# Two attention layers, gated experts and a final attention block

A Trainium2 kernel in raw Bass, and a series of changes to it. Each change is traced through the code, then its result is given.

The kernel runs eight phases one after another: `phase_mask`, `phase_tokens` for stages 0, 1 and 2 with `phase_attention` between them, `phase_experts` and `phase_last`. They hand data on through scratch tensors in DRAM. Inside most phases each engine has its own block and loops over the 8 batches, over 32 head groups or over the experts, often in pairs so that buffers such as `xin`, `cin` and `xo` alternate by parity. Semaphores order the engines: a producer usually adds 1 per instruction or 16 per transfer, and a consumer waits for a count computed from its loop index, such as the batch number `n`. After a phase its semaphores are cleared and `nc.all_engine_barrier()` holds all engines.

## The inputs

The reference program's inputs, by name, type and shape:

~~~text
x: float32 [8, 512, 256]
ctx_1024: float32 [8, 512, 256]
mask_Bx1xS2_bf1: bool [8, 1, 512]
L0_xattn_Wk: float32 [256, 256]
L0_xattn_bk: float32 [256]
L0_xattn_Wv: float32 [256, 256]
L0_xattn_bv: float32 [256]
L0_xattn_Wq: float32 [256, 256]
L0_xattn_bq: float32 [256]
L0_xattn_Wo: float32 [256, 256]
L0_xattn_bo: float32 [256]
L0_ffn_ln1_g: float32 [256]
L0_ffn_ln1_b: float32 [256]
L0_ffn_ln2_g: float32 [256]
L0_ffn_ln2_b: float32 [256]
L0_ffn_w_qkv: float32 [256, 768]
L0_ffn_w_o: float32 [256, 256]
L0_ffn_w_gate: float32 [256, 8]
L0_ffn_w1: float32 [8, 256, 1024]
L0_ffn_b1: float32 [8, 1024]
L0_ffn_w2: float32 [8, 1024, 256]
L0_ffn_b2: float32 [8, 256]
L1_xattn_Wq: float32 [256, 256]
L1_xattn_bq: float32 [256]
L1_xattn_Wk: float32 [256, 256]
L1_xattn_bk: float32 [256]
L1_xattn_Wv: float32 [256, 256]
L1_xattn_bv: float32 [256]
L1_ffn_w_gate: int32 [768, 256]
L1_ffn_w_up: int32 [768, 256]
L1_ffn_w_down: int32 [256, 768]
~~~

## The kernel

This version passes the check below. Parts that the changes do not touch are left out, as marked.

~~~python
import numpy as np
import concourse.bass as bass
from concourse import mybir
from contextlib import ExitStack
F32 = mybir.dt.float32
BF16 = mybir.dt.bfloat16
I32 = mybir.dt.int32
U8 = mybir.dt.uint8
ALU = mybir.AluOpType
ACT = mybir.ActivationFunctionType
AX = mybir.AxisListType
ds = bass.ds
P = 128
B, S, D = 8, 512, 256
TT = S // P
DC = D // P
H, HD = 16, 16
HP = 32
GH = 4
NG = H // GH
G_ALL = B * NG
EPS = 1e-5
NEG = -1e30
E_N, FF = 8, 1024
FC = FF // P
# ... lines 26 to 28 left out
NPART = 3
NTERM = 6
KM = NTERM * HD
K_MAX = KM + 1
K_EXP = KM + 1 + NPART
class Chain:
    def __init__(self, eng, sem):
        self.eng, self.sem, self.n = eng, sem, 0
# ... lines 37 to 40 left out
    def reset(self):
        self.eng.sem_clear(self.sem)
        self.n = 0
def by_pairs(eng, body):
    with eng.Fori(0, B // 2 - 1) as i:
        for par in range(2):
            body(i * 2 + par, par)
    for par in range(2):
        body(B - 2 + par, par)
def pair_index(n, par):
    return (n - par) // 2 if isinstance(n, int) else None
def inverse_deviations(pool, c, mv, rstd, var_ready, rstd_ready, times):
# ... lines 53 to 55 left out
    pool.wait_ge(own, 2)
    with pool.Fori(0, times) as k:
        pool.wait_ge(var_ready, k + 1)
        pool.tensor_tensor(var[:], mv[:, :, 1], eps[:], ALU.add).then_inc(own, 1)
        pool.wait_ge(own, k + 3)
        pool.tensor_tensor(rstd[:], var[:], power[:], ALU.pow).then_inc(rstd_ready, 1)
class Ctx:
    def __init__(self, nc, tag, stack):
        self.nc, self.tag, self.stack, self.sems = nc, tag, stack, []
    def sb(self, name, shape, dt=F32):
        return self.stack.enter_context(self.nc.sbuf_tensor(f"{self.tag}_{name}", shape, dt))
    def ps(self, name, shape, dt=F32):
        return self.stack.enter_context(self.nc.psum_tensor(f"{self.tag}_{name}", shape, dt))
    def sem(self, name):
        self.sems.append(self.stack.enter_context(self.nc.semaphore(f"{self.tag}_{name}")))
        return self.sems[-1]
def phase_tokens(nc, c, stage, w, scr):
    xin = [c.sb(f"xin{p}", [P, TT, D]) for p in range(2)]
    cin = [c.sb(f"cin{p}", [P, DC, S] if stage == 0 else [P, NG, S]) for p in range(2)]
    y = c.sb("y", [P, TT, D])
    y0 = [c.sb(f"y0{p}", [P, TT, D]) for p in range(2)]
    XS = 2 if stage == 1 else 1
    XL = 2 if stage == 2 else 1
    yT = c.sb("yT", [P, DC, S])
    stats = c.sb("stats", [P, TT, 6])
    mv = c.sb("mv", [P, TT, 2])
    rstd = c.sb("rstd", [P, TT])
    xo = [c.sb(f"xo{p}", [P, TT, D]) for p in range(2)]
    ident = c.sb("ident", [P, P])
    psT = c.ps("psT", [P, DC * S])
    psQ = [c.ps(f"psQ{k}", [P, S]) for k in range(2)]
    psV = [c.ps(f"psV{k}", [P, 512]) for k in range(2)]
    if stage < 2:
        full = c.sb("full", [P, 2, DC, S])
# ... lines 90 to 115 left out
    x_in = [c.sem(f"x_in{p}") for p in range(2)]
    c_in = [c.sem(f"c_in{p}") for p in range(2)]
    x_used, c_used = c.sem("x_used"), c.sem("c_used")
    y_ready, tr_ps, yT_ready = c.sem("y_ready"), c.sem("tr_ps"), c.sem("yT_ready")
    q_ps, q_free, v_ps, v_free = c.sem("q_ps"), c.sem("q_free"), c.sem("v_ps"), c.sem("v_free")
    full_ready, split_done = c.sem("full_ready"), c.sem("split_done")
    v_ready = c.sem("v_ready")
    qk_out = [c.sem(f"qk_out{p}") for p in range(2)]
    v_out = [c.sem(f"v_out{p}") for p in range(2)]
    x_out = [c.sem(f"x_out{p}") for p in range(2)]
    xo_ready, gates_ready, logit_ready, exp_ready = (
        c.sem("xo_ready"), c.sem("gates_ready"), c.sem("logit_ready"), c.sem("exp_ready"))
    yT_used = c.sem("yT_used")
    y0_ready = c.sem("y0_ready")
    var_ready, rstd_ready = c.sem("var_ready"), c.sem("rstd_ready")
    c.half_power = (c.sb("power", [P, TT]), c.sb("var", [P, TT]), c.sb("eps", [P, TT]), c.sem("pool_own"))
    NORMS = 2 if stage == 1 else 1
    dve_own, act_own = c.sem("dve_own"), c.sem("act_own")
    QK = 4
    VU = {0: TT, 1: 2 * TT, 2: 2 * TT}[stage]
    QKD = 2 * DC * NPART
# ... lines 137 to 150 left out
    with nc.Block() as block:
        @block.sync
        def _(sp):
            for tile, src in consts:
                sp.dma_start(tile[:], src).then_inc(const_in, 16)
            def load(n, par):
                sp.wait_ge(x_used, n + 1)
                sp.dma_start(xin[par][:], scr["x_src"][ds(n, 1)].rearrange("o (t p) d -> p (o t) d", p=P)
                             ).then_inc(x_in[par], 16)
                if stage == 2:
                    sp.dma_start(y0[par][:], scr["y_src"][ds(n, 1)].rearrange("o (t p) d -> p (o t) d", p=P)
                                 ).then_inc(x_in[par], 16)
                sp.wait_ge(c_used, n + 1)
                if stage == 0:
                    src = scr["c_src"][ds(n, 1)].rearrange("o (c p) s -> p (o c) s", p=P)
                else:
                    src = scr["c_src"][ds(n * NG, NG)].rearrange("g p s -> p g s")
                sp.dma_start(cin[par][:], src).then_inc(c_in[par], 16)
            def store(n, par):
                if stage > 0:
                    sp.wait_ge(xo_ready, n + 1)
                    sp.dma_start(scr["x_dst"][ds(n, 1)].rearrange("o (t p) d -> p (o t) d", p=P), xo[par][:]
                                 ).then_inc(x_out[par], 16)
                if stage == 1:
                    sp.wait_ge(y0_ready, n + 1)
                    sp.dma_start(scr["y_dst"][ds(n, 1)].rearrange("o (t p) d -> p (o t) d", p=P), y0[par][:]
                                 ).then_inc(x_out[par], 16)
                if stage == 2:
                    sp.wait_ge(yT_ready, n * DC + DC)
                    sp.dma_start(scr["xfT"][ds(n, 1)].rearrange("o (c p) s -> p (o c) s", p=P), yT[:]
                                 ).then_inc(v_out[par], 16)
                    sp.wait_ge(gates_ready, n + 1)
                    sp.dma_start(scr["gates"][ds(n, 1)].rearrange("o p t e -> p (o t) e"), gate[par][:]
                                 ).then_inc(qk_out[par], 16)
                    return
                for k in range(2):
                    sp.wait_ge(split_done, n * 2 + k + 1)
                    for blk in range(DC):
                        at = 0
                        for r in range(NPART):
# ... lines 191 to 193 left out
                            sp.dma_start(scr["qk"][ds(n * DC + blk, 1), k, at:at + m].rearrange("o t p s -> p (o t) s"),
                                         src).then_inc(qk_out[par], 16)
                            at += m
                sp.wait_ge(v_ready, n + 1)
# ... lines 198 to 201 left out
            load(0, 0)
            def body(n, par):
                if not (isinstance(n, int) and n == B - 1):
                    load(n + 1, 1 - par)
                store(n, par)
            by_pairs(sp, body)
            for par in range(2):
                if stage < 2:
                    sp.wait_ge(qk_out[par], 16 * QKD * (B // 2))
                else:
                    sp.wait_ge(qk_out[par], 16 * (B // 2))
                sp.wait_ge(v_out[par], 16 * (B // 2))
                if stage > 0:
                    sp.wait_ge(x_out[par], 16 * XS * (B // 2))
        @block.gpsimd
        def _(pool):
            pool.memset(ident[:], 0.0).then_inc(set_done, 1)
            pool.wait_ge(set_done, 1)
            pool.affine_select(out=ident[:], in_=ident[:], compare_op=ALU.not_equal, fill=1.0, base=0,
                               pattern=[[-1, P]], channel_multiplier=1).then_inc(set_done, 1)
            pool.memset(ones[:], 1.0).then_inc(set_done, 1)
            if stage < 2:
                for p in range(2):
                    pool.memset(vaug[p][:], 0.0).then_inc(set_done, 1)
                pool.wait_ge(set_done, 5)
                for p in range(2):
                    pool.memset(vaug[p][:, :, :, HD:HD + 1], 1.0).then_inc(set_done, 1)
            else:
                pool.memset(lower[:], 0.0).then_inc(set_done, 1)
                pool.wait_ge(set_done, 4)
                pool.affine_select(out=lower[:], in_=lower[:], compare_op=ALU.is_ge, fill=1.0, base=0,
                                   pattern=[[-1, E_N], [1, E_N]], channel_multiplier=0).then_inc(set_done, 1)
            inverse_deviations(pool, c, mv, rstd, var_ready, rstd_ready, B * NORMS)
        n_set = 7 if stage < 2 else 5
        @block.vector
        def _(dve):
# ... lines 238 to 240 left out
            norms = [0]
            def norm(n, src, dst):
                for t in range(TT):
                    last = dve.bn_stats(stats[:, t, :], src[:, t, :])
                link(last)
                for t in range(TT):
                    last = dve.bn_aggr(mv[:, t, :], stats[:, t, :])
                last.then_inc(var_ready, 1)
                norms[0] += 1
                dve.wait_ge(rstd_ready, n * NORMS + norms[0])
                for t in range(TT):
                    last = dve.tensor_scalar(dst[:, t, :], src[:, t, :], mv[:, t, 0:1], rstd[:, t:t + 1],
                                             ALU.subtract, ALU.mult)
                return last
            def split(n, par, k):
                dve.wait_ge(full_ready, n * QK + DC * (k + 1))
                dve.wait_ge(split_done, n * 2 + k)
                a = parts[par]
                link(dve.tensor_tensor(rest[:], full[:, k], a[:, k, 0], ALU.subtract))
                link(dve.tensor_copy(a[:, k, 1], rest[:]))
                dve.tensor_tensor(a[:, k, 2], rest[:], a[:, k, 1], ALU.subtract).then_inc(split_done, 1)
            def values(n, par):
                dve.wait_ge(v_out[par], (n - par) * 8)
                for t in range(TT):
                    dve.wait_ge(v_ps, n * VU + (VU - TT) + t + 1)
                    src = psV[t % 2][:, 0:D].rearrange("p (h d) -> p h d", h=H)
                    dst = vaug[par][:, t, :, 0:HD]
                    if stage == 0:
                        last = dve.tensor_tensor(dst, src, bv[:].rearrange("p (h d) -> p h d", h=H), ALU.add)
                    else:
                        last = dve.tensor_copy(dst, src)
                    last.then_inc(v_free, 1)
                dve.drain().then_inc(v_ready, 1)
            def body(n, par):
                dve.wait_ge(x_in[par], (n - par) * (8 * XL) + 16 * XL)
                if stage > 0:
                    dve.wait_ge(x_out[par], (n - par) * (8 * XS))
                    for t in range(TT):
                        dve.wait_ge(v_ps, n * VU + t + 1)
                        last = dve.tensor_tensor(xo[par][:, t, :], psV[t % 2][:, 0:D],
                                                 (y0 if stage == 2 else xin)[par][:, t, :], ALU.add)
                        last.then_inc(v_free, 1)
                    dve.drain().then_inc(xo_ready if stage == 1 else v_ready, 1)
                    if stage == 1:
                        dve.sem_inc(x_used, 1)
                        link(norm(n, xo[par], y0[par]))
                        dve.sem_inc(y0_ready, 1)
                        src = y0[par]
                    else:
                        src = xo[par]
                else:
                    src = xin[par]
                dve.wait_ge(tr_ps, n)
                norm(n, src, y)
                dve.drain().then_inc(y_ready, 1)
                if stage == 0:
                    dve.sem_inc(x_used, 1)
                if stage == 2:
                    link(dve.tensor_tensor(xo[par][:], xo[par][:], xin[par][:], ALU.add))
                    dve.sem_inc(x_used, 1)
                    dve.sem_inc(xo_ready, 1)
                    experts(n, par)
                else:
                    dve.wait_ge(qk_out[par], (n - par) * (8 * QKD))
                    split(n, par, 0)
                    if stage == 0:
                        values(n, par)
                        split(n, par, 1)
                    else:
                        split(n, par, 1)
                        values(n, par)
                link.reset()
                norms[0] = 0
# ... lines 314 to 342 left out
        def _(act):
# ... lines 344 to 346 left out
            if stage == 0:
                link(act.mul(bq[:], bq[:], 0.25))
            def project(n, par, k, scale, bias):
                act.wait_ge(split_done, n * 2)
                for u in range(DC):
                    act.wait_ge(q_ps, n * QK + DC * k + u + 1)
# ... lines 353 to 362 left out
            def transposed(n, par):
# ... lines 364 to 367 left out
                else:
# ... lines 369 to 371 left out
                    for u in range(DC):
                        act.activation(yT[:, u, :], psT[:, u * S:(u + 1) * S], ACT.Identity,
                                       bias=lnb[:, u:u + 1], scale=lng[:, u:u + 1]).then_inc(yT_ready, 1)
            with act.Fori(0, B // 2) as i:
                for par in range(2):
# ... lines 377 to 390 left out
        def _(pe):
# ... lines 392 to 395 left out
            per_T = 1 if stage == 0 else DC
            def project(n, k, src, wt):
                for u in range(DC):
                    pe.wait_ge(q_free, n * QK + DC * k + u + 1)
                    for d in range(DC):
                        last = pe.matmul(psQ[u][:], wt[:, d, u * P:(u + 1) * P], src[:, d, :],
                                         start=d == 0, stop=d == DC - 1)
                    last.then_inc(q_ps, 1)
            def values(n, src):
                for t in range(TT):
                    pe.wait_ge(v_free, n * VU + (VU - TT) + t + 1)
# ... lines 407 to 409 left out
                    last.then_inc(v_ps, 1)
                return last
            def out_proj(n, par):
                for t in range(TT):
                    pe.wait_ge(v_free, n * VU + t + 1)
                    for g in range(NG):
                        last = pe.matmul(psV[t % 2][:, 0:D], cin[par][:, g, t * P:(t + 1) * P], wo[:, g, :],
                                         start=g == 0, stop=stage == 2 and g == NG - 1)
                    if stage == 1:
                        last = pe.matmul(psV[t % 2][:, 0:D], ones[:], bo[:], start=False, stop=True)
                    last.then_inc(v_ps, 1)
            with pe.Fori(0, B // 2) as i:
                for par in range(2):
                    n = i * 2 + par
                    pe.wait_ge(c_in[par], (n - par) * 8 + 16)
                    if stage == 0:
                        project(n, 0, cin[par], wk)
                        values(n, cin[par])
                        pe.drain().then_inc(c_used, 1)
                    else:
# ... lines 430 to 445 left out
                    else:
                        for t in range(TT):
                            pe.wait_ge(v_free, n * VU + TT + t + 1)
                            for d in range(DC):
                                last = pe.matmul(psV[t % 2][:, 0:E_N], yT[:, d, t * P:(t + 1) * P], wg[:, d, :],
                                                 start=d == 0, stop=d == DC - 1)
                            last.then_inc(v_ps, 1)
                    pe.drain().then_inc(yT_used, 1)
def half_of(x):
    return x // 2
def quarter_of(x):
    return x // 4
def phase_attention(nc, c, causal, scr):
    SLOTS = 8
    LA = 2
    U = GH * TT
    NP_BUF = 8
    K6 = [c.sb(f"K6_{s}", [K_EXP, GH, S], BF16) for s in range(SLOTS)]
    Q6 = [c.sb(f"Q6_{s}", [K_EXP, GH, S], BF16) for s in range(SLOTS)]
    V = [c.sb(f"V_{s}", [P, TT, GH * HP]) for s in range(SLOTS)]
    NM_BUF = 4
# ... lines 467 to 478 left out
    NS, NE = 2, 4
# ... lines 480 to 493 left out
    N_LOAD = 3 if causal else 4
# ... lines 495 to 504 left out
    with nc.Block() as block:
        @block.gpsimd
        def _(pool):
            pool.memset(identb[:], 0.0).then_inc(set_done, 1)
            pool.memset(sel[:], 0.0).then_inc(set_done, 1)
            pool.wait_ge(set_done, 2)
            pool.affine_select(out=identb[:], in_=identb[:], compare_op=ALU.not_equal, fill=1.0, base=0,
                               pattern=[[-1, P]], channel_multiplier=1).then_inc(set_done, 1)
            v = sel[:].rearrange("p (i m) -> p i m", i=GH)
            pool.affine_select(out=v, in_=v, compare_op=ALU.not_equal, fill=1.0, base=-HD,
                               pattern=[[-HP, GH], [0, HP]], channel_multiplier=1).then_inc(set_done, 1)
            if causal:
                pool.memset(cmq[:], 0.0).then_inc(set_done, 1)
                pool.memset(cmk[:], 0.0).then_inc(set_done, 1)
                pool.wait_ge(set_done, 6)
                pool.affine_select(out=cmq[:], in_=cmq[:], compare_op=ALU.is_ge, fill=NEG, base=0,
                                   pattern=[[-1, P]], channel_multiplier=1).then_inc(set_done, 1)
                pool.affine_select(out=cmk[:], in_=cmk[:], compare_op=ALU.is_ge, fill=NEG, base=0,
                                   pattern=[[1, P]], channel_multiplier=-1).then_inc(set_done, 1)
            pool.sem_inc(on_ready, 2)
            with pool.Fori(0, G_ALL // 2) as i:
                for s in range(2):
                    pool.wait_ge(rc_ready, i * 2 + (2 + s + 1))
                    pool.wait_ge(o_out[s], i * 16)
                    pool.tensor_tensor(on[s][:], oT[s][:], rc[s][:], ALU.mult).then_inc(on_ready, 1)
        @block.sync
        def _(sp):
            def load(G, s):
                if not (isinstance(G, int) and G < SLOTS):
                    sp.wait_ge(oT_ready, G - SLOTS + 1)
                g = s % NG
                blk, half = g // 2, g % 2
                row = (G - g) // 2 + blk if isinstance(G, int) else half_of(G - g) + blk
                for k, tile in ((0, K6[s]), (1, Q6[s])):
                    src = scr["qk"][ds(row, 1), k].rearrange("o t (d e h) n -> (o t d) e (h n)", d=HD, e=2)
                    sp.dma_start(tile[0:KM].rearrange("p h n -> p (h n)"), src[:, half, :]).then_inc(g_in[s], 16)
                b = (G - g) // NG if isinstance(G, int) else quarter_of(G - g)
                sp.dma_start(V[s][:], scr["v"][ds(b, 1), :, g * GH * HP:(g + 1) * GH * HP]
                             .rearrange("o (t p) c -> p (o t) c", p=P)).then_inc(g_in[s], 16)
                if not causal:
                    sp.dma_start(K6[s][KM:KM + 1, :, :],
                                 scr["mask"][ds(b, 1), :].unsqueeze(1).to_broadcast([1, GH, S])
                                 ).then_inc(g_in[s], 16)
            sp.wait_ge(rows_set, 1)
            for G in range(SLOTS):
                load(G, G)
            def maxima(G, s):
                sp.wait_ge(nrow_ready, G + 1)
                for r in range(NPART):
                    sp.dma_start(Q6[s][KM + 1 + r:KM + 2 + r, :, :],
                                 nrow[s % 2][r * GH:(r + 1) * GH, :]).then_inc(nrow_in[s % 2], 16)
            def result(G, s):
                sp.wait_ge(on_ready, 2 + G + 1)
                sp.dma_start(scr["o"][ds(G, 1)].rearrange("o p s -> p (o s)"), on[s % 2][:]
                             ).then_inc(o_out[s % 2], 16)
            maxima(0, 0)
            def step(G, s):
                if not last_of(G, 1):
                    maxima(G + 1, (s + 1) % SLOTS)
                if isinstance(G, int) and G == 0:
                    return
                result(G - 1, (s - 1) % SLOTS)
                if not last_of(G, SLOTS - 1):
                    load(G + SLOTS - 1, (s - 1) % SLOTS)
            steps(sp, 0, step)
            result(G_ALL - 1, (G_ALL - 1) % SLOTS)
            for k in range(2):
                sp.wait_ge(o_out[k], 16 * (G_ALL // 2))
        @block.tensor
        def _(pe):
# ... lines 575 to 607 left out
            def maxima(G, s):
                pe.wait_ge(nparts_ready, G + 1)
                pe.wait_ge(rc_ready, G)
                for t in range(TT):
                    last = pe.transpose(psMb[0:NPART * GH, t * P:(t + 1) * P], nparts[:, t, :], identb[:])
                last.then_inc(nT_ps, 1)
            def denominators(G, s):
                pe.wait_ge(oT_ready, G + 1)
                pe.wait_ge(nrow_ready, G + 3 if not last_of(G, 2) else G_ALL)
                if isinstance(G, int) and G > G_ALL - 3:
                    pe.wait_ge(rc_ready, 2 + G)
                pe.matmul(psM[:], sel[:], oT[s % 2][:], start=True, stop=True).then_inc(den_ps, 1)
            for G in range(LA):
                pe.wait_ge(g_in[G], 16 * N_LOAD)
# ... lines 622 to 655 left out
        def _(act):
            def evacuate(G, s):
                act.wait_ge(pv_done, G * U + U)
                act.wait_ge(on_ready, G + 1)
                act.copy(oT[s % 2][:], psO[:]).then_inc(oT_ready, 1)
            def step(G, s):
                for j in range(U):
                    t = j // GH
                    n = S - t * P if causal else S
                    act.wait_ge(e_ps, G * U + j + 1)
                    if not (isinstance(G, int) and G == 0 and j < NP_BUF):
                        act.wait_ge(pv_done, G * U + j + 1 - NP_BUF)
                    act.activation(prob[j % NP_BUF][:, 0:n], psE[j % NE][:, 0:n], ACT.Exp).then_inc(p_ready, 1)
                    if j == 1 and not (isinstance(G, int) and G == 0):
                        evacuate(G - 1, (s - 1) % SLOTS)
            steps(act, 0, step)
            evacuate(G_ALL - 1, (G_ALL - 1) % SLOTS)
        @block.vector
        def _(dve):
# ... lines 675 to 703 left out
            def divide(G, s):
                dve.wait_ge(den_ps, G + 1)
                dve.wait_ge(on_ready, G + 1)
                dve.reciprocal(rc[s % 2][:], psM[:]).then_inc(rc_ready, 1)
            for G in range(LA):
                for j in range(U):
# ... lines 710 to 728 left out
def phase_experts(nc, c, w, scr):
    NT = B * TT
# ... lines 731 to 744 left out
    LAG = 2
    def units(eng, body, per_expert=None):
        with eng.Fori(0, E_N // 2) as i:
            for ep in range(2):
# ... lines 749 to 753 left out
    with nc.Block() as block:
        @block.sync
        def _(sp):
            sp.sem_inc(w_used, 2)
            with sp.Fori(0, E_N // 2) as i:
                for ep in range(2):
                    e = i * 2 + ep
                    sp.wait_ge(w_used, e + 1)
                    sp.dma_start(w1[ep][:], scr["w1"][ds(e, 1)].rearrange("o (c p) f -> p (o c) f", p=P)
                                 ).then_inc(w_in[ep], 16)
                    sp.dma_start(w2[ep][:], scr["w2"][ds(e, 1)].rearrange("o (c p) d -> p (o c) d", p=P)
                                 ).then_inc(w_in[ep], 16)
                    sp.dma_start(b2[ep][:], scr["b2"][ds(e, 1), :]).then_inc(w_in[ep], 16)
                    sp.dma_start(b1[ep][:], scr["b1"][ds(e, 1)].rearrange("o p f -> p (o f)")).then_inc(w_in[ep], 16)
            sp.wait_ge(y_free, E_N * B * TT + TT)
            for b in range(B):
                sp.dma_start(scr["x2"][b].rearrange("(t p) d -> p t d", p=P), acc[:, b * TT:(b + 1) * TT, :]
                             ).then_inc(out_done, 16)
            sp.wait_ge(out_done, 16 * B)
        @block.gpsimd
        def _(pool):
            pool.memset(ones[:], 1.0).then_inc(ones_set, 1)
            for b in range(B):
                pool.dma_start(xf[:, :, b * S:(b + 1) * S], scr["xfT"][b].rearrange("(c p) s -> p c s", p=P)
                               ).then_inc(in_sb, 16)
                pool.dma_start(acc[:, b * TT:(b + 1) * TT, :], scr["base"][b].rearrange("(t p) d -> p t d", p=P)
                               ).then_inc(in_sb, 16)
                pool.dma_start(gates[:, b * TT:(b + 1) * TT, :], scr["gates"][b]).then_inc(in_sb, 16)
        n_in = 16 * 3 * B
        @block.tensor
        def _(pe):
            pe.wait_ge(in_sb, n_in)
            pe.wait_ge(ones_set, 1)
            pe.sem_inc(h_ready, 4)
            pe.sem_inc(y_free, TT)
            def body(W, e, ep, tb, q):
                pe.wait_ge(w_in[ep], (e - ep) * 32 + 64)
                def first(f):
                    pe.wait_ge(h_ready, W * FC + (f + 1))
                    for d in range(DC):
                        last = pe.matmul(psH[f % 4][:], w1[ep][:, d, f * P:(f + 1) * P], xf[:, d, ds(tb * S, S)],
                                         start=d == 0, stop=d == DC - 1)
                    last.then_inc(h_ps, 1)
                def second(f):
                    pe.wait_ge(h_ready, W * FC + (f + 1 + 4))
                    if f == 0:
                        pe.wait_ge(y_free, W * TT + TT)
                    for t in range(TT):
                        last = pe.matmul(psY[t][:, 0:D], hT[q][:, f, t * P:(t + 1) * P], w2[ep][:, f, :],
                                         start=f == 0, stop=False)
                        if f == FC - 1:
                            pe.matmul(psY[t][:, 0:D], ones[:], b2[ep][:], start=False, stop=True).then_inc(y_ps, 1)
                for f in range(FC):
                    first(f)
                    if f >= LAG:
                        second(f - LAG)
                for f in range(FC - LAG, FC):
                    second(f)
            with pe.Fori(0, E_N // 2) as i:
                for ep in range(2):
                    with pe.Fori(0, B // 2) as k:
                        for q in range(2):
                            body(i * (2 * B) + k * 2 + (ep * B + q), i * 2 + ep, ep, k * 2 + q, q)
                    pe.drain().then_inc(w_used, 1)
        @block.scalar
        def _(act):
            act.wait_ge(in_sb, n_in)
            def body(W, e, ep, tb, q):
                act.wait_ge(w_in[ep], (e - ep) * 32 + 64)
                for f in range(FC):
                    act.wait_ge(h_ps, W * FC + (f + 1))
                    act.activation(hT[q][:, f, :], psH[f % 4][:], ACT.Gelu_apprx_tanh,
                                   bias=b1[ep][:, f:f + 1]).then_inc(h_ready, 1)
            units(act, body)
        @block.vector
        def _(dve):
            dve.wait_ge(in_sb, n_in)
            def body(W, e, ep, tb, q):
                for t in range(TT):
                    dve.wait_ge(y_ps, W * TT + (t + 1))
                    row = acc[:, ds(tb * TT + t, 1), :].rearrange("p o d -> p (o d)")
                    g = gates[:, ds(tb * TT + t, 1), ds(e, 1)].rearrange("p o e -> p (o e)")
                    dve.scalar_tensor_tensor(out=row, in0=psY[t][:, 0:D], scalar=g, in1=row,
                                             op0=ALU.mult, op1=ALU.add).then_inc(y_free, 1)
            units(dve, body)
def phase_last(nc, c, w, scr):
# ... lines 840 to 871 left out
    NORMS = 2
    GU = 2 * DC + F2C
    UU = TT + F2C
    BU = 3 * TT
    TU = TT + 2
    consts = [(wi[0][:], w["gate"]), (wi[1][:], w["up"]), (wi[2][:], w["down"]), (wq[:], w["wq"]), (wk[:], w["wk"]),
              (wv[:], w["wv"]), (bq[:], w["bq"]), (bk[:], w["bk"]), (bv[:], w["bv"])]
    with nc.Block() as block:
        @block.sync
        def _(sp):
            for dst, src in consts:
                sp.dma_start(dst, src).then_inc(const_in, 16)
            sp.sem_inc(x_used, 2)
            sp.sem_inc(c_used, 2)
            def load(n, par):
                sp.wait_ge(x_used, n + 1)
                sp.dma_start(xin[par][:], scr["x2"][ds(n, 1)].rearrange("o (t p) d -> p (o t) d", p=P)
                             ).then_inc(x_in[par], 16)
                sp.wait_ge(c_used, n + 1)
                sp.dma_start(cin[par][:], scr["ctxT"][ds(n, 1)].rearrange("o (c p) s -> p (o c) s", p=P)
                             ).then_inc(c_in[par], 16)
            load(0, 0)
            def body(n, par):
                if not (isinstance(n, int) and n == B - 1):
                    load(n + 1, 1 - par)
                sp.wait_ge(xo_ready, n + 1)
                sp.dma_start(scr["out"][ds(n, 1)].rearrange("o (t p) d -> p (o t) d", p=P), xo[par][:]
                             ).then_inc(x_out[par], 16)
            by_pairs(sp, body)
            for par in range(2):
                sp.wait_ge(x_out[par], 16 * (B // 2))
        @block.gpsimd
        def _(pool):
            pool.memset(ident[:], 0.0).then_inc(set_done, 1)
            pool.wait_ge(set_done, 1)
            pool.affine_select(out=ident[:], in_=ident[:], compare_op=ALU.not_equal, fill=1.0, base=0,
                               pattern=[[-1, P]], channel_multiplier=1).then_inc(set_done, 1)
            inverse_deviations(pool, c, mv, rstd, var_ready, rstd_ready, B * NORMS)
        @block.vector
        def _(dve):
# ... lines 912 to 916 left out
            norms = [0]
            def norm(n, src):
                for t in range(TT):
                    last = dve.bn_stats(stats[:, t, :], src[:, t, :])
                link(last)
                for t in range(TT):
                    last = dve.bn_aggr(mv[:, t, :], stats[:, t, :])
                last.then_inc(var_ready, 1)
                norms[0] += 1
                dve.wait_ge(rstd_ready, n * NORMS + norms[0])
                for t in range(TT):
                    last = dve.tensor_scalar(y[:, t, :], src[:, t, :], mv[:, t, 0:1], rstd[:, t:t + 1],
                                             ALU.subtract, ALU.mult)
                last.then_inc(y_ready, 1)
            with dve.Fori(0, B // 2) as i:
                for par in range(2):
                    n = i * 2 + par
                    dve.wait_ge(x_in[par], i * 16 + 16)
                    dve.wait_ge(t_ps, n * TU)
                    norm(n, xin[par])
                    for t in range(TT):
                        dve.wait_ge(b_ps, n * BU + t + 1)
                        dve.tensor_tensor(vv[:, t, :], psB[t % 2][:, 0:D], bv[:], ALU.add).then_inc(b_free, 1)
                    for t in range(TT):
                        dve.wait_ge(u_ps, n * UU + t + 1)
# ... lines 942 to 946 left out
                    for t in range(TT):
                        dve.wait_ge(b_ps, n * BU + TT + t + 1)
                        dve.scalar_tensor_tensor(out=x3[:, t, :], in0=psB[t % 2][:, 0:D], scalar=rec[:, t:t + 1],
                                                 in1=xin[par][:, t, :], op0=ALU.mult, op1=ALU.add).then_inc(b_free, 1)
                    dve.drain().then_inc(x_used, 1)
                    norm(n, x3)
                    for f in range(F2C):
                        dve.wait_ge(u_ps, n * UU + TT + f + 1)
                        dve.wait_ge(sg_ready, n * F2C + f + 1)
                        dve.scalar_tensor_tensor(out=hT[:, f, :], in0=psU[f % 2][:], scalar=SCALE2, in1=sg[:, f % 2, :],
                                                 op0=ALU.mult, op1=ALU.mult).then_inc(u_free, 1)
                    dve.wait_ge(x_out[par], i * 16)
                    for t in range(TT):
                        dve.wait_ge(b_ps, n * BU + 2 * TT + t + 1)
                        dve.scalar_tensor_tensor(out=xo[par][:, t, :], in0=psB[t % 2][:, 0:D], scalar=SCALE2,
                                                 in1=x3[:, t, :], op0=ALU.mult, op1=ALU.add).then_inc(b_free, 1)
                    dve.drain().then_inc(xo_ready, 1)
                    link.reset()
                    norms[0] = 0
        @block.scalar
        def _(act):
            act.wait_ge(const_in, 16 * len(consts))
            with act.Fori(0, B // 2) as i:
                for par in range(2):
                    n = i * 2 + par
                    for u in range(DC):
                        act.wait_ge(g_ps, n * GU + u + 1)
                        act.activation(kT[:, u, :], psG[u][:], ACT.Identity, bias=bk[:, u:u + 1]).then_inc(g_free, 1)
                    act.wait_ge(t_ps, n * TU + 1)
                    act.copy(yT[:].rearrange("p c s -> p (c s)"), psT[:]).then_inc(t_free, 1)
                    for u in range(DC):
                        act.wait_ge(g_ps, n * GU + DC + u + 1)
                        act.activation(qT[:, u, :], psG[u][:], ACT.Identity, bias=bq[:, u:u + 1]).then_inc(g_free, 1)
                    for t in range(TT):
                        act.wait_ge(max_ready, n * TT + t + 1)
                        act.activation(pr[:, t, :], psU[t % 2][:], ACT.Exp, bias=nmax[:, t:t + 1],
                                       accum_out=tot[:, t:t + 1]).then_inc(s_free, 1)
                    act.drain().then_inc(sum_ready, TT)
                    for t in range(TT):
                        act.wait_ge(t_ps, n * TU + 1 + t + 1)
                        act.copy(pT[:, :, t * P:(t + 1) * P], psT[:, (t % 2) * S:(t % 2 + 1) * S]
                                 .rearrange("p (k q) -> p k q", k=TT)).then_inc(t_free, 1)
                    act.wait_ge(t_ps, n * TU + TU)
                    act.copy(yT[:].rearrange("p c s -> p (c s)"), psT[:]).then_inc(t_free, 1)
                    for f in range(F2C):
                        act.wait_ge(g_ps, n * GU + 2 * DC + f + 1)
                        if f >= 2:
                            act.wait_ge(u_free, n * F2C + f - 1)
                        act.activation(sg[:, f % 2, :], psG[f % 2][:], ACT.Silu, scale=SCALE2).then_inc(g_free, 1)
                        act.drain().then_inc(sg_ready, 1)
        @block.tensor
        def _(pe):
            pe.wait_ge(const_in, 16 * len(consts))
            pe.wait_ge(w_ready, 1)
            pe.wait_ge(set_done, 2)
            pe.sem_inc(g_free, 2)
            pe.sem_inc(b_free, 2)
            def wide(n, j, bank, wt, u, src):
                for d in range(DC):
                    last = pe.matmul(bank[:], wt[:, d, u * P:(u + 1) * P], src[:, d, :], start=d == 0, stop=d == DC - 1)
                return last
            with pe.Fori(0, B // 2) as i:
                for par in range(2):
                    n = i * 2 + par
                    pe.wait_ge(c_in[par], i * 16 + 16)
                    for u in range(DC):
                        pe.wait_ge(g_free, n * GU + u + 1)
                        wide(n, u, psG[u], wk, u, cin[par]).then_inc(g_ps, 1)
                    for t in range(TT):
                        pe.wait_ge(b_free, n * BU + t + 1)
                        for d in range(DC):
# ... lines 1018 to 1066 left out
                    for t in range(TT):
                        pe.wait_ge(b_free, n * BU + 2 * TT + t + 1)
                        for f in range(F2C):
                            last = pe.matmul(psB[t % 2][:, 0:D], hT[:, f, t * P:(t + 1) * P], wdown[:, f, :],
                                             start=f == 0, stop=f == F2C - 1)
                        last.then_inc(b_ps, 1)
def phase_mask(nc, c, mask, dst):
    m8, row = c.sb("m8", [B, S], U8), c.sb("row", [B, S], BF16)
    m_in, m_ready, m_out = c.sem("in"), c.sem("ready"), c.sem("out")
    with nc.Block() as block:
        @block.sync
        def _(sp):
            sp.dma_start(m8[:], mask).then_inc(m_in, 16)
            sp.wait_ge(m_ready, 1)
            sp.dma_start(dst, row[:]).then_inc(m_out, 16)
            sp.wait_ge(m_out, 16)
        @block.vector
        def _(dve):
            dve.wait_ge(m_in, 16)
            dve.tensor_scalar(row[:], m8[:], 1.0, -NEG, ALU.subtract, ALU.mult).then_inc(m_ready, 1)
def build(nc, a, out):
    def scratch(name, shape, dt=F32):
        return nc.dram_tensor(f"s_{name}", shape, dt).ap()
    qk0, qk1 = (scratch(f"qk{k}", [B * DC, 2, NTERM, P, S], BF16) for k in range(2))
    v0, v1 = (scratch(f"v{k}", [B, S, H * HP]) for k in range(2))
    o0, o1 = (scratch(f"o{k}", [G_ALL, P, S]) for k in range(2))
    mask = scratch("mask", [B, S], BF16)
    x1, y1, base, x2 = (scratch(n, [B, S, D]) for n in ("x1", "y1", "base", "x2"))
    xfT = scratch("xfT", [B, D, S])
    gates = scratch("gates", [B, P, TT, E_N])
    def chunks(ap):
        return ap.rearrange("(c p) n -> p c n", p=P)
    def phase(tag, run, *args):
        with ExitStack() as stack:
            c = Ctx(nc, tag, stack)
            run(nc, c, *args)
            for sem in c.sems:
                nc.sync.sem_clear(sem)
            nc.all_engine_barrier()
    phase("mask", phase_mask, a["mask"], mask)
    phase("t0", phase_tokens, 0,
          {"wk": chunks(a["wk0"]), "wq": chunks(a["wq0"]), "wv": chunks(a["wv0"]), "bk": a["bk0"], "bq": a["bq0"],
           "bv": a["bv0"].partition_broadcast(P)},
          {"x_src": a["x"], "c_src": a["ctxT"], "qk": qk0, "v": v0})
    phase("a0", phase_attention, False, {"qk": qk0, "v": v0, "mask": mask, "o": o0})
    phase("t1", phase_tokens, 1,
          {"wk": chunks(a["wk1"]), "wq": chunks(a["wq1"]), "wv": chunks(a["wv1"]), "wo": chunks(a["wo0"]),
           "bo": a["bo0"], "lng": a["g1"], "lnb": a["be1"]},
          {"x_src": a["x"], "c_src": o0, "x_dst": x1, "y_dst": y1, "qk": qk1, "v": v1})
    phase("a1", phase_attention, True, {"qk": qk1, "v": v1, "o": o1})
    phase("t2", phase_tokens, 2,
          {"wo": chunks(a["wo1"]), "lng": a["g2"], "lnb": a["be2"], "wg": chunks(a["wg"])},
          {"x_src": x1, "y_src": y1, "c_src": o1, "x_dst": base, "xfT": xfT, "gates": gates})
    phase("ex", phase_experts, {}, {"w1": a["w1"], "w2": a["w2"], "b1": a["b1"], "b2": a["b2"], "xfT": xfT,
                                    "base": base, "gates": gates, "x2": x2})
    phase("la", phase_last,
          {"gate": chunks(a["gate"]), "up": chunks(a["up"]), "down": chunks(a["down"]), "wq": chunks(a["wq2"]),
           "wk": chunks(a["wk2"]), "wv": chunks(a["wv2"]), "bq": a["bq2"], "bk": a["bk2"],
           "bv": a["bv2"].partition_broadcast(P)},
          {"x2": x2, "ctxT": a["ctxT"], "out": out})
def kernel(**inputs):
    import concourse.bacc as bacc
    from concourse.bass_utils import run_bass_kernel_spmd
    t = {k: np.asarray(v) for k, v in inputs.items()}
    order = np.array([(blk * 8 + h) * HD + d for blk in range(DC) for d in range(HD) for h in range(8)])
    def cols(v):
        return v.reshape(-1, P).T
# ... lines 1134 to 1156 left out
    for name, v in arrays.items():
        feed[f"in_{name}"] = np.ascontiguousarray(v)
        args[name] = nc.dram_tensor(f"in_{name}", v.shape, mybir.dt.from_np(v.dtype), kind="ExternalInput").ap()
    out = nc.dram_tensor("out_x", (B, S, D), F32, kind="ExternalOutput").ap()
# ... lines 1161 to 1163 left out
~~~

## The check

Each version is built for the chip and then run in the instruction-level simulator with its race detector on. The run must end, and the outputs must be finite and agree with the reference within bounds. A version can fail by a data race (a PSUM bank conflict among them), a semaphore race, a deadlock, NaN or inf, wrong values, a read of memory that it has not written, or a refusal by the build. The simulator fills memory that was never written with NaN and refuses most reads of bytes that still belong to an earlier tile.

## Change 1, to the kernel above

~~~diff
--- before.py
+++ after.py
@@ -966,9 +966,7 @@
         @block.scalar
         def _(act):
             act.wait_ge(const_in, 16 * len(consts))
-            with act.Fori(0, B // 2) as i:
-                for par in range(2):
-                    n = i * 2 + par
+            def body(n, par):
                     for u in range(DC):
                         act.wait_ge(g_ps, n * GU + u + 1)
                         act.activation(kT[:, u, :], psG[u][:], ACT.Identity, bias=bk[:, u:u + 1]).then_inc(g_free, 1)
@@ -994,6 +992,7 @@
                             act.wait_ge(u_free, n * F2C + f - 1)
                         act.activation(sg[:, f % 2, :], psG[f % 2][:], ACT.Silu, scale=SCALE2).then_inc(g_free, 1)
                         act.drain().then_inc(sg_ready, 1)
+            by_pairs(act, body)
         @block.tensor
         def _(pe):
             pe.wait_ge(const_in, 16 * len(consts))
~~~

The scalar engine's loop over batches in `phase_last` becomes a function `body(n, par)` driven by `by_pairs`, which loops over all pairs but the last and writes that one out with constant indices. Two things are to be checked: whether `by_pairs` runs each `n` exactly once and in order, and whether every wait in `body` reaches the same count from `n` and `par` alone as it did inside the loop.

`by_pairs` opens `eng.Fori(0, B // 2 - 1)`. With `B` = 8 that gives i = 0, 1, 2, and `body(i * 2 + par, par)` takes n = 0 to 5, parity 0 before parity 1. After the loop, `body(B - 2 + par, par)` takes 6 and 7. The old `act.Fori(0, B // 2)` took the same eight numbers in the same order, so each batch is handled once.

The counts in the function are written with `n`: `n * GU + u + 1` on `g_ps`, `n * TU + 1` on `t_ps`, `n * TT + t + 1` on `max_ready`, `n * F2C + f - 1` on `u_free`. The names `u`, `t` and `f` come from Python loops inside the function. For n = 6 the first `t_ps` wait is 37 and the `max_ready` waits are 25 to 28, which i = 3 with parity 0 also gave.

One pass still adds DC + DC + F2C = GU to `g_free` and 1 + 4 + 1 = TU to `t_free`. The other engines therefore meet the counts they wait for, and the shared `kT`, `qT`, `pr` and `pT` stay behind the same waits.

Verdict: it passes the check.

Result: the version passed the check.

## Change 2, to the kernel above

~~~diff
--- before.py
+++ after.py
@@ -272,13 +272,12 @@
                     last.then_inc(v_free, 1)
                 dve.drain().then_inc(v_ready, 1)
             def body(n, par):
-                dve.wait_ge(x_in[par], (n - par) * (8 * XL) + 16 * XL)
+                dve.wait_ge(x_in[par], (n - par) * 8 + 16)
                 if stage > 0:
-                    dve.wait_ge(x_out[par], (n - par) * (8 * XS))
+                    dve.wait_ge(x_out[par], (n - par) * 8)
                     for t in range(TT):
                         dve.wait_ge(v_ps, n * VU + t + 1)
-                        last = dve.tensor_tensor(xo[par][:, t, :], psV[t % 2][:, 0:D],
-                                                 (y0 if stage == 2 else xin)[par][:, t, :], ALU.add)
+                        last = dve.tensor_tensor(xo[par][:, t, :], psV[t % 2][:, 0:D], xin[par][:, t, :], ALU.add)
                         last.then_inc(v_free, 1)
                     dve.drain().then_inc(xo_ready if stage == 1 else v_ready, 1)
                     if stage == 1:
~~~

The vector engine's `body` in `phase_tokens` now waits on `x_in` at 16 per batch of a parity in every stage and on `x_out` at 16 per batch of a parity in stages 1 and 2, and adds `xin` to `psV` in stage 2 as well. Two things are to be checked: whether those counts cover every transfer that increments `x_in[par]` and `x_out[par]`, and whether `xin[par]` is the residual that stage 2 must add to `psV`.

In stage 2 `load` issues two transfers per batch on `x_in[par]`, into `xin[par]` and into `y0[par]`, and each ends in `.then_inc(x_in[par], 16)`. Batch 0 therefore takes `x_in[0]` to 32, while `body` waits for `(n - par) * 8 + 16`, which is 16. SP does not wait between the two. The Trainium skill's DMA page says that each engine of a transfer posts its own +1, and that two transfers in flight on one semaphore fill each other's count. Either transfer, or parts of both, can make the 16, so the wait in batch 0 of `t2` does not show that `xin[0]` has landed.

On `x_out[par]`, stage 2 stores once per batch and 16 is right. Stage 1 stores `xo[par]` and `y0[par]`, 32 in all. There DVE has first waited for the load of batch `n`, queued on SP behind both stores of batch n - 2, and the same page says that earlier descriptors on the same queue of the same engine have then finished reading.

The residual is a second fault: `xin[par]` holds `x1`, where the kernel above adds `y1`. That shows only when outputs are compared. The ambiguous `x_in` wait is met before it, as a semaphore race.

Verdict: it fails with a semaphore race.

Result: the version failed with a semaphore race.

~~~text
SemaphoreRace: DVE (I-12227) waits for semaphore $229 t2_x_in0 >= 16, which can be met by SP (I-12076) (incremented it to 16) and also by SP (I-12077) (incremented it to 32): on hardware the wait may pass after either.
~~~

## Change 3, to the kernel above

~~~diff
--- before.py
+++ after.py
@@ -73,9 +73,7 @@
     xin = [c.sb(f"xin{p}", [P, TT, D]) for p in range(2)]
     cin = [c.sb(f"cin{p}", [P, DC, S] if stage == 0 else [P, NG, S]) for p in range(2)]
     y = c.sb("y", [P, TT, D])
-    y0 = [c.sb(f"y0{p}", [P, TT, D]) for p in range(2)]
-    XS = 2 if stage == 1 else 1
-    XL = 2 if stage == 2 else 1
+    y0 = c.sb("y0", [P, TT, D])
     yT = c.sb("yT", [P, DC, S])
     stats = c.sb("stats", [P, TT, 6])
     mv = c.sb("mv", [P, TT, 2])
@@ -126,7 +124,6 @@
     xo_ready, gates_ready, logit_ready, exp_ready = (
         c.sem("xo_ready"), c.sem("gates_ready"), c.sem("logit_ready"), c.sem("exp_ready"))
     yT_used = c.sem("yT_used")
-    y0_ready = c.sem("y0_ready")
     var_ready, rstd_ready = c.sem("var_ready"), c.sem("rstd_ready")
     c.half_power = (c.sb("power", [P, TT]), c.sb("var", [P, TT]), c.sb("eps", [P, TT]), c.sem("pool_own"))
     NORMS = 2 if stage == 1 else 1
@@ -157,9 +154,6 @@
                 sp.wait_ge(x_used, n + 1)
                 sp.dma_start(xin[par][:], scr["x_src"][ds(n, 1)].rearrange("o (t p) d -> p (o t) d", p=P)
                              ).then_inc(x_in[par], 16)
-                if stage == 2:
-                    sp.dma_start(y0[par][:], scr["y_src"][ds(n, 1)].rearrange("o (t p) d -> p (o t) d", p=P)
-                                 ).then_inc(x_in[par], 16)
                 sp.wait_ge(c_used, n + 1)
                 if stage == 0:
                     src = scr["c_src"][ds(n, 1)].rearrange("o (c p) s -> p (o c) s", p=P)
@@ -170,10 +164,6 @@
                 if stage > 0:
                     sp.wait_ge(xo_ready, n + 1)
                     sp.dma_start(scr["x_dst"][ds(n, 1)].rearrange("o (t p) d -> p (o t) d", p=P), xo[par][:]
-                                 ).then_inc(x_out[par], 16)
-                if stage == 1:
-                    sp.wait_ge(y0_ready, n + 1)
-                    sp.dma_start(scr["y_dst"][ds(n, 1)].rearrange("o (t p) d -> p (o t) d", p=P), y0[par][:]
                                  ).then_inc(x_out[par], 16)
                 if stage == 2:
                     sp.wait_ge(yT_ready, n * DC + DC)
@@ -212,7 +202,7 @@
                     sp.wait_ge(qk_out[par], 16 * (B // 2))
                 sp.wait_ge(v_out[par], 16 * (B // 2))
                 if stage > 0:
-                    sp.wait_ge(x_out[par], 16 * XS * (B // 2))
+                    sp.wait_ge(x_out[par], 16 * (B // 2))
         @block.gpsimd
         def _(pool):
             pool.memset(ident[:], 0.0).then_inc(set_done, 1)
@@ -272,20 +262,18 @@
                     last.then_inc(v_free, 1)
                 dve.drain().then_inc(v_ready, 1)
             def body(n, par):
-                dve.wait_ge(x_in[par], (n - par) * (8 * XL) + 16 * XL)
+                dve.wait_ge(x_in[par], (n - par) * 8 + 16)
                 if stage > 0:
-                    dve.wait_ge(x_out[par], (n - par) * (8 * XS))
+                    dve.wait_ge(x_out[par], (n - par) * 8)
                     for t in range(TT):
                         dve.wait_ge(v_ps, n * VU + t + 1)
-                        last = dve.tensor_tensor(xo[par][:, t, :], psV[t % 2][:, 0:D],
-                                                 (y0 if stage == 2 else xin)[par][:, t, :], ALU.add)
+                        last = dve.tensor_tensor(xo[par][:, t, :], psV[t % 2][:, 0:D], xin[par][:, t, :], ALU.add)
                         last.then_inc(v_free, 1)
                     dve.drain().then_inc(xo_ready if stage == 1 else v_ready, 1)
                     if stage == 1:
                         dve.sem_inc(x_used, 1)
-                        link(norm(n, xo[par], y0[par]))
-                        dve.sem_inc(y0_ready, 1)
-                        src = y0[par]
+                        link(norm(n, xo[par], y0))
+                        src = y0
                     else:
                         src = xo[par]
                 else:
@@ -1091,7 +1079,7 @@
     v0, v1 = (scratch(f"v{k}", [B, S, H * HP]) for k in range(2))
     o0, o1 = (scratch(f"o{k}", [G_ALL, P, S]) for k in range(2))
     mask = scratch("mask", [B, S], BF16)
-    x1, y1, base, x2 = (scratch(n, [B, S, D]) for n in ("x1", "y1", "base", "x2"))
+    x1, base, x2 = (scratch(n, [B, S, D]) for n in ("x1", "base", "x2"))
     xfT = scratch("xfT", [B, D, S])
     gates = scratch("gates", [B, P, TT, E_N])
     def chunks(ap):
@@ -1112,11 +1100,11 @@
     phase("t1", phase_tokens, 1,
           {"wk": chunks(a["wk1"]), "wq": chunks(a["wq1"]), "wv": chunks(a["wv1"]), "wo": chunks(a["wo0"]),
            "bo": a["bo0"], "lng": a["g1"], "lnb": a["be1"]},
-          {"x_src": a["x"], "c_src": o0, "x_dst": x1, "y_dst": y1, "qk": qk1, "v": v1})
+          {"x_src": a["x"], "c_src": o0, "x_dst": x1, "qk": qk1, "v": v1})
     phase("a1", phase_attention, True, {"qk": qk1, "v": v1, "o": o1})
     phase("t2", phase_tokens, 2,
           {"wo": chunks(a["wo1"]), "lng": a["g2"], "lnb": a["be2"], "wg": chunks(a["wg"])},
-          {"x_src": x1, "y_src": y1, "c_src": o1, "x_dst": base, "xfT": xfT, "gates": gates})
+          {"x_src": x1, "c_src": o1, "x_dst": base, "xfT": xfT, "gates": gates})
     phase("ex", phase_experts, {}, {"w1": a["w1"], "w2": a["w2"], "b1": a["b1"], "b2": a["b2"], "xfT": xfT,
                                     "base": base, "gates": gates, "x2": x2})
     phase("la", phase_last,
~~~

`y0` becomes one buffer instead of two, its store to and reload from `y1` are removed, and stage 2 adds `xin` to `psV`. Two things are to be checked: whether the waits on `x_in` and `x_out` match the transfers that remain in each stage, and whether the `x1` data in `xin[par]` is the residual that stage 2 must add to `psV`.

`load` now adds 16 to `x_in[par]` per batch in every stage, and the wait `(n - par) * 8 + 16` asks for 16, 32, 48 and 64. `store` sends `xo[par]` once per batch in stages 1 and 2, so `(n - par) * 8` on `x_out[par]` covers every earlier store of that parity, and the closing wait is 64. The single `y0` is written and read by DVE alone, with `dve.drain().then_inc(y_ready, 1)` before the next batch writes it. The counts hold.

In stage 1 `xo[par]` is `psV` plus `xin`, and goes out as `x1`. `norm(n, xo[par], y0)` then subtracts each token's mean and multiplies by `rstd`, and `src = y0` makes this normalised tensor the input of the second attention block. The kernel above stores it as `y1`, and stage 2 adds it: `psV` + y1, then + x1 for `base`.

Here stage 2 forms `psV` + x1, and the later `xin[par]` addition makes `base` equal `psV` + 2 · x1. The sum of a residual and a projection is not its own normalised form. `norm(n, src, y)` also starts from that sum. The values are finite, ordered and wrong.

Verdict: it gives wrong values.

Result: the version gave wrong values.

~~~text
output 0 (8, 512, 256): relative error 6.588e-02 (under 2e-2 is asked for); farthest at (2, 153, 162): 219.9370880126953 for -1175.03369140625
~~~

## Change 4, to the kernel above

~~~diff
--- before.py
+++ after.py
@@ -522,11 +522,15 @@
                 pool.affine_select(out=cmk[:], in_=cmk[:], compare_op=ALU.is_ge, fill=NEG, base=0,
                                    pattern=[[1, P]], channel_multiplier=-1).then_inc(set_done, 1)
             pool.sem_inc(on_ready, 2)
-            with pool.Fori(0, G_ALL // 2) as i:
+            def scale(i, s):
+                pool.wait_ge(rc_ready, i * 2 + (2 + s + 1))
+                pool.wait_ge(o_out[s], i * 16)
+                pool.tensor_tensor(on[s][:], oT[s][:], rc[s][:], ALU.mult).then_inc(on_ready, 1)
+            for s in range(2):
+                scale(0, s)
+            with pool.Fori(1, G_ALL // 2) as i:
                 for s in range(2):
-                    pool.wait_ge(rc_ready, i * 2 + (2 + s + 1))
-                    pool.wait_ge(o_out[s], i * 16)
-                    pool.tensor_tensor(on[s][:], oT[s][:], rc[s][:], ALU.mult).then_inc(on_ready, 1)
+                    scale(i, s)
         @block.sync
         def _(sp):
             def load(G, s):
~~~

In `phase_attention`, the gpsimd loop that writes `on` moves into a function `scale(i, s)`, whose first pair is written out before a `Fori` starting at 1. Two things are to be checked: whether the first pair and the loop together reach every `rc_ready` count once and in order, and whether the `o_out[s]` wait keeps each write of `on[s]` behind the store of its previous contents.

`G_ALL` is 8 * 4 = 32, so the old loop ran i = 0 to 15 with s = 0, 1 and waited on `rc_ready` at `i * 2 + (2 + s + 1)`: 3, 4, 5 and so on up to 34. Now `scale(0, 0)` and `scale(0, 1)` wait for 3 and 4, and `pool.Fori(1, G_ALL // 2)` goes on with i = 1 to 15, waiting for 5 to 34. The 32 multiplications come once each in the old order. Each adds 1 to `on_ready` on top of the 2 from `pool.sem_inc(on_ready, 2)`.

`result` sends group G from `on[s % 2]` after `on_ready` has reached 2 + G + 1, and adds 16 to `o_out[s % 2]`. Before pass i writes `on[s]`, at most i stores of that parity can have been released, because the next needs the increment this write makes. A count of `i * 16` is therefore reached only with all i complete.

For i = 0 the wait is 0, and no earlier group has used the buffer. For i = 1 it is 16, the store of group s. At i = 15 it is 240, fifteen stores. Each write of `on[s]` stays behind the store of its previous contents.

Verdict: it passes the check.

Result: the version passed the check.
